# A change to a kernel

A Trainium2 kernel in raw Bass. Each change is traced through the code before it is run; then its result is given, and at the end why.

## The inputs

The reference program's inputs, by name, type and shape:

~~~text
x: float32 [16, 128, 512]
ctx_2048: float32 [16, 128, 512]
L0_xattn_Wq: float32 [512, 128]
L0_xattn_Wkv: float32 [1024, 128]
L0_xattn_Wout: float32 [128, 512]
L0_xattn_bout: float32 [128]
L0_ffn_w_gate: float32 [2048, 512]
L0_ffn_w_up: float32 [2048, 512]
L0_ffn_w_down: float32 [512, 2048]
L1_xattn_Wq: float32 [128, 128]
L1_xattn_bq: float32 [128]
L1_xattn_Wk: float32 [128, 128]
L1_xattn_bk: float32 [128]
L1_xattn_Wv: float32 [128, 128]
L1_xattn_bv: float32 [128]
L1_xattn_Wo: float32 [128, 128]
L1_xattn_bo: float32 [128]
L1_ffn_gate_weight: float32 [32, 512]
L1_ffn_gate_up_proj: float32 [32, 384, 512]
L1_ffn_down_proj: float32 [32, 512, 192]
L1_ffn_similarity: float32 [32, 32]
~~~

## The kernel

This version passes the check below. Parts that the changes do not touch are left out, as marked.

~~~python
import concourse.bass as bass
from concourse import mybir
from contextlib import ExitStack
F32 = mybir.dt.float32
F16 = mybir.dt.float16
BF16 = mybir.dt.bfloat16
U32 = mybir.dt.uint32
I32 = mybir.dt.int32
ACT = mybir.ActivationFunctionType
ALU = mybir.AluOpType
AX = mybir.AxisListType
P = 128
B, S, D = 16, 128, 512
KD = D // P
H = 8
DH0 = 64
DH1 = 16
# ... lines 18 to 27 left out
WS = 64.0
HS = 2.0 ** -10
def block_products(nc, out, pairs, start, stop):
    for n, (a, b) in enumerate(pairs):
        last = nc.tensor.matmul(out, a, b, start=start and n == 0, stop=stop and n == len(pairs) - 1)
    return last
# ... lines 34 to 40 left out
        block = ctx.enter_context(nc.Block())
# ... lines 42 to 58 left out
        def _(act):
            act.wait_ge(step, B + 1)
            act.activation(root[:, :], veps[:, :], ACT.Sqrt).then_inc(rooted, 1)
# ... lines 62 to 66 left out
        block = ctx.enter_context(nc.Block())
        @block.sync
        def _(sp):
            for src, raw, _, _ in items:
                sp.dma_start(raw, src).then_inc(loaded, 16)
            sp.wait_ge(loaded, 16 * len(items))
        @block.gpsimd
        def _(pool):
            pool.wait_ge(loaded, 16 * len(items))
            for _, raw, _, _ in items:
                pool.tensor_scalar(raw, raw, WS, None, ALU.mult).then_inc(scaled, 1)
        @block.scalar
        def _(act):
            for n, (_, raw, hi, _) in enumerate(items):
                act.wait_ge(scaled, n + 1)
                act.activation(hi, raw, ACT.Copy).then_inc(high, 1)
        @block.vector
        def _(dve):
            for n, (_, raw, hi, lo) in enumerate(items):
                dve.wait_ge(high, n + 1)
                dve.tensor_tensor(lo, raw, hi, ALU.subtract)
def prepare_attention(nc, tag, items, consts, ctx_load, pool_sets, vector_sets, stats, mv, rstd, x_in=None):
    with ExitStack() as ctx:
        sem = lambda n: ctx.enter_context(nc.semaphore(tag + n))
# ... lines 91 to 94 left out
        block = ctx.enter_context(nc.Block())
# ... lines 96 to 108 left out
        def _(pool):
            for place, value, _ in pool_sets[:2]:
                pool.memset(place, value).then_inc(zeroed, 1)
            pool.wait_ge(loaded, 16 * len(items))
            for _, raw, _, _ in items:
                pool.tensor_scalar(raw, raw, WS, None, ALU.mult).then_inc(scaled, 1)
            for place, value, _ in pool_sets[2:]:
                pool.memset(place, value).then_inc(zeroed, 1)
# ... lines 117 to 167 left out
def clear(nc, semaphores):
    with nc.Block() as block:
        @block.gpsimd
        def _(pool):
            nc.clear_and_free_semaphores(semaphores)
# ... lines 173 to 176 left out
def need(eng, sem, count):
    if not isinstance(count, int) or count > 0:
        eng.wait_ge(sem, count)
# ... lines 180 to 193 left out
def attention(nc, layer, x_all, stats, mv, rstd, d):
# ... lines 195 to 203 left out
    MR = 64 if L0 else 96
# ... lines 205 to 208 left out
    semaphores = []
    with ExitStack() as ctx:
        sb = lambda n, s, t: ctx.enter_context(nc.sbuf_tensor(f"a{layer}_{n}", s, t))
        sem = lambda n: semaphores.append(nc.alloc_semaphore(name=f"a{layer}_{n}")) or semaphores[-1]
        ps = lambda n, s: ctx.enter_context(nc.psum_tensor(f"a{layer}_{n}", s, F32))
# ... lines 214 to 216 left out
            wo = sb("wo", [P, KD, P], F32)
# ... lines 218 to 224 left out
            w_h, w_l = sb("w_h", [P, 5, P], F16), sb("w_l", [P, 5, P], F16)
            wo = sb("wo", [P, PAIRS, P], F32)
            vecs = sb("vecs", [P, 5], F32)
            bout = vecs[:, 4:5]
            bv = sb("bv", [P, P], F32)
            cos, sin = sb("cos", [P, D], F32), sb("sin", [P, D], F32)
            rot_a, rot_b = sb("rot_a", [P, 2, D], F32), sb("rot_b", [P, 2, D], F32)
            q_st, k_st = sb("q_st", [P, 2, H, D], F16), sb("k_st", [P, 2, H, D], F16)
            scratch = nc.dram_tensor("a1_scratch", (2, 4, P, D), F16, kind="Internal").ap()
        qk_h, qk_l = sb("qk_h", [P, NQK if L0 else 2, D], F16), sb("qk_l", [P, NQK if L0 else 2, D], F16)
# ... lines 235 to 238 left out
        ctx_in = sb("ctx_in", [P, D], F32)
        xn = sb("xn", [P, D], F32)
        xh, xl = sb("xh", [P, D], F16), sb("xl", [P, D], F16)
        ch, cl = sb("ch", [P, D], F16), sb("cl", [P, D], F16)
        negmax = sb("negmax", [P, 2, KD], F32)
        ident32 = sb("ident32", [P, P], F32)
        mask4 = sb("mask4", [KD, KD, P], F32)
        probs = sb("probs", [P, RAWS, KD, D], F32)
        p_h, p_l = sb("p_h", [P, 2, KD, D], F16), sb("p_l", [P, 2, KD, D], F16)
        sums = sb("sums", [P, 2, D], F32)
        plain = sb("plain", [P, 2, D], F32)
        heads_out = sb("heads_out", [P, PAIRS, D], F32)
        ps_max, ps_st, ps_o = ps("ps_max", [P, 2, D]), ps("ps_st", [P, 2, D]), ps("ps_o", [P, 2, D])
        ps_misc, ps_tr = ps("ps_misc", [P, D]), ps("ps_tr", [P, D])
# ... lines 253 to 258 left out
        words = lambda a: a.rearrange("p a k h n -> p (a k h) n").bitcast(U32)
        def first_context(sp):
            sp.dma_start(ctx_in[:, :], d["ctx"][0, :, :]).then_inc(ctx_loaded, 16)
# ... lines 262 to 287 left out
        block = ctx.enter_context(nc.Block())
        FIRST = 6
        def first_bank(t):
            return (ps_misc[:, :], ps_tr[:, :], ps_st[:, 0, :], ps_st[:, 1, :], ps_o[:, 0, :], ps_o[:, 1, :])[t % FIRST]
# ... lines 292 to 314 left out
            def load_context(n):
                src = d["ctx"][n, :, :] if isinstance(n, int) else d["ctx"][bass.ds(n, 1), :, :].rearrange("a p n -> p (a n)")
                sp.dma_start(ctx_in[:, :], src).then_inc(ctx_loaded, 16)
# ... lines 318 to 356 left out
            def split_inputs(n):
                need(pool, in_high, n + 1)
                need(pool, projected, TILES * n)
                pool.tensor_tensor(xl[:, :], xn[:, :], xh[:, :], ALU.subtract)
            def split_context():
                pool.tensor_tensor(cl[:, :], ctx_in[:, :], ch[:, :], ALU.subtract).then_inc(inputs_split, 1)
            def normalise(n, p):
                need(pool, recip, PAIRS * n + p + 1)
                if p == 0:
                    need(pool, out_proj, n)
                pool.tensor_tensor(heads_out[:, p, :], plain[:, p % 2, :], sums[:, p % 2, :], ALU.mult).then_inc(pair_done, 1)
# ... lines 368 to 370 left out
            def rotate(n, m):
                need(pool, rot_step, 4 * n + 2 * m + 2)
                pool.tensor_tensor(rot_a[:, m, :], rot_a[:, m, :], rot_b[:, m, :], ALU.add).then_inc(rotated, 1)
            def rotated_lows(n, m):
                need(pool, evac_high, 2 * n + m + 1)
                pool.tensor_tensor(qk_l[:, m, :], rot_a[:, m, :], qk_h[:, m, :], ALU.subtract).then_inc(lows, 1)
# ... lines 377 to 466 left out
            def transpose_maxima(batch, h):
                g = H * batch[0] + h
                need(pe, maxed, 4 * g + 4)
                need(pe, maxrow, g)
                nc.tensor.transpose(ps_tr[0:KD, 0:P], negmax[:, h % 2, :], ident32[:, :]).then_inc(tposed, 1)
# ... lines 472 to 503 left out
            def project_out(m):
                need(pe, pair_done, PAIRS * (m + 1))
                block_products(nc, ps_misc[:, :], [(wo[:, k, :], heads_out[:, k, :]) for k in range(PAIRS)], True, True).then_inc(out_proj, 1)
# ... lines 507 to 554 left out
            def rotated_high(n, m):
                need(act, rotated, 2 * n + m + 1)
                if m == 0:
                    need(act, stacked, 16 * STACKS * n)
                act.activation(qk_h[:, m, :], rot_a[:, m, :], ACT.Copy).then_inc(evac_high, 1)
# ... lines 560 to 566 left out
            def input_highs(n):
                need(act, normed, n + 1)
                need(act, ctx_loaded, 16 * n + 16)
                need(act, projected, TILES * n)
                act.activation(xh[:, :], xn[:, :], ACT.Copy)
                act.activation(ch[:, :], ctx_in[:, :], ACT.Copy).then_inc(in_high, 1)
            def exponential(batch, h, j):
                g = H * batch[0] + h
                need(act, p_split, KD * (g - RAWS) + j + 1)
                need(act, scores, 4 * g + j + 1)
                act.activation(probs[:, h % RAWS, j, :], ps_st[:, j % 2, :], ACT.Exp, scale=1.0 if L0 else DH1 ** -0.5).then_inc(exped, 1)
# ... lines 578 to 582 left out
            def take_out(n, h):
                if not L0 and h % 2 != 1:
                    return
                u = h if L0 else h // 2
                half = slice(64 * (u % 2), 64 * (u % 2) + 64)
                slot = (u // 2) % 2
                need(act, weighted, KD * (H * n + h) + KD)
                need(act, pair_done, PAIRS * n + u // 2 - 1)
                act.activation(sums[half, slot, :], ps_o[64:128, u % 2, :], ACT.Copy)
                act.activation(plain[half, slot, :], ps_o[0:64, u % 2, :], ACT.Copy).then_inc(o_out, 1)
# ... lines 593 to 629 left out
        def _(dve):
            def norm(n):
                need(dve, inputs_split, n)
                dve.tensor_scalar(xn[:, :], dynamic(x_all, n), dynamic(mv, n)[:, 0:1], dynamic(rstd, n),
                                  ALU.subtract, ALU.mult).then_inc(normed, 1)
            def maxima(batch, h, t):
                g = H * batch[0] + h
                need(dve, max_scores, 4 * g + t + 1)
                if t == 0:
                    need(dve, tposed, g - 1)
                dve.tensor_reduce(negmax[:, h % 2, t:t + 1], ps_max[:, t % 2, :], AX.X, ALU.max, negate=True).then_inc(maxed, 1)
            def maxima_rows(batch, h):
                n, par = batch
                need(dve, tposed, H * n + h + 1)
                dst = (q_hm if L0 else q_st)[MR:MR + KD, par, h, :].rearrange("p (a n) -> p a n", a=KD)
                dve.tensor_tensor(dst, ps_tr[0:KD, 0:P].unsqueeze(1).to_broadcast([KD, KD, P]), mask4[:, :, :], ALU.mult).then_inc(maxrow, 1)
            def tile_work(n, par, t, bank=ps_misc[:, :]):
# ... lines 647 to 656 left out
                if t < 4:
                    m = t // 2
                    need(dve, lows, 2 * n + m - 1)
                    table, dst = (sin, rot_b) if t % 2 else (cos, rot_a)
# ... lines 661 to 665 left out
            def invert(m, p, quarter):
                if quarter == 0:
                    need(dve, o_out, UNITS * m + 2 * p + 2)
                part = sums[:, p % 2, D // 4 * quarter:D // 4 * quarter + D // 4]
                ins = dve.reciprocal(part, part)
                if quarter == 3:
                    ins.then_inc(recip, 1)
            def add_residual(m):
                need(dve, out_proj, m + 1)
                xb = dynamic(x_all, m)
                dve.scalar_tensor_tensor(xb, ps_misc[:, :], bout if not L0 else bout[:, :], xb, ALU.add, ALU.add).then_inc(residual, 1)
                need(dve, residual, m + 1)
                dve.bn_stats(dynamic(stats, m), xb)
# ... lines 679 to 704 left out
            if not L0:
                dve.tensor_scalar(vecs[:, 0:4], vecs[:, 0:4], WS, None, ALU.mult).then_inc(bias_set, 1)
                dve.tensor_scalar(bv[:, :], bv[:, :], WS, None, ALU.mult).then_inc(bias_set, 1)
                dve.wait_ge(bias_set, 2)
# ... lines 709 to 721 left out
    clear(nc, semaphores)
def quantise_weights(nc, wq, means, d):
    N = KD * FF
    with ExitStack() as ctx:
        sb = lambda n, s, t: ctx.enter_context(nc.sbuf_tensor("qw_" + n, s, t))
        sem = lambda n: ctx.enter_context(nc.semaphore("qw_" + n))
# ... lines 728 to 733 left out
        loaded, step, one_set, summed = [sem(f"loaded{n}") for n in range(3)], sem("step"), sem("one_set"), sem("summed")
        block = ctx.enter_context(nc.Block())
        @block.sync
        def _(sp):
            for n, name in enumerate(("wgT", "wuT", "wdT")):
                sp.dma_start(raw[:, n, :].rearrange("p (k n) -> p k n", k=N // d[name].shape[1]),
                             d[name].rearrange("(k p) n -> p k n", p=P)).then_inc(loaded[n], 16)
            for n in range(3):
                sp.wait_ge(loaded[n], 16)
        @block.gpsimd
        def _(pool):
            pool.memset(ones[:, :], 1.0).then_inc(one_set, 1)
        @block.tensor
        def _(pe):
            pe.wait_ge(one_set, 1)
            for n in range(3):
                pe.wait_ge(step, 9 * n + 2)
                nc.tensor.matmul(total[:, n:n + 1], ones[:, :], psum_in[:, n:n + 1], start=True, stop=True).then_inc(summed, 1)
        @block.vector
        def _(dve):
            for n in range(3):
                at = [9 * n]
                def link(ins):
                    at[0] += 1
                    ins.then_inc(step, 1)
                    dve.wait_ge(step, at[0])
                dve.wait_ge(loaded[n], 16)
                w = raw[:, n, :]
                link(dve.tensor_reduce(part[:, n, :], w.rearrange("p (a b) -> p a b", a=P), AX.X, ALU.add, apply_absolute_value=True))
                link(dve.tensor_reduce(psum_in[:, n:n + 1], part[:, n, :], AX.X, ALU.add))
                dve.wait_ge(summed, n + 1)
                link(dve.tensor_scalar(means[:, n:n + 1], total[:, n:n + 1], 1.0 / (D * FF), Q_EPS, ALU.mult, ALU.max))
                link(dve.reciprocal(inv[:, n:n + 1], means[:, n:n + 1]))
                link(dve.tensor_scalar(w, w, inv[:, n:n + 1], 1.0, ALU.mult, ALU.min))
                link(dve.tensor_scalar(w, w, -1.0, MAGIC, ALU.max, ALU.add))
# ... lines 769 to 774 stand in the diff
    CH = (B // G) * NC_
    LAG = 19
    PREPARED_AT = (2, 6, 10, 14)
    HALF = FF // 2
    VECTOR_BLOCKS = (0, 2, 3)
    with ExitStack() as ctx:
        sb = lambda n, s, t: ctx.enter_context(nc.sbuf_tensor("f_" + n, s, t))
        sem = lambda n: ctx.enter_context(nc.semaphore("f_" + n))
        wq = sb("wq", [P, 3, KD * FF], BF16)
        means = sb("means", [P, 3], F32)
        quantise_weights(nc, wq, means, d)
        wg = wq[:, 0, :].rearrange("p (k n) -> p k n", k=KD)
        wu = wq[:, 1, :].rearrange("p (k n) -> p k n", k=KD)
        wd = wq[:, 2, :].rearrange("p (k n) -> p k n", k=NC_)
        had = sb("had", [P, NA, NA * P], F16)
        ones = sb("ones", [P, P], F32)
        ident32 = sb("ident32", [P, P], F32)
        xn = sb("xn", [P, 2, D], F32)
# ... lines 793 to 800 left out
        hh, hl = sb("hh", [P, 2, NC_, G * P], F16), sb("hl", [P, 2, NC_, G * P], F16)
# ... lines 802 to 809 left out
        ps_gu = ctx.enter_context(nc.psum_tensor("f_gu", [P, 2, G * P], F32))
        ps_qT = ctx.enter_context(nc.psum_tensor("f_ps_qT", [P, NC_ // 2, P], BF16))
        ps_misc = ctx.enter_context(nc.psum_tensor("f_misc", [P, D], F32))
        (const_in, const_set, had_set, shifted, normed, amax_step, amax_ready, x_rounded, xq_ready, diag_ready, x_tposed, xT_kept, spread, gs_ready,
         g_done, u_done, gate_scaled, silued, h_ready, paired, butterflied, high_done, low_done, f_done, peaked, peak_step, scale_ready, rounded,
         q_ready, q_tposed, qT_kept, y_done, y_added, nothing_set, lower_cleared) = (sem(n) for n in (
# ... lines 816 to 818 left out
        block = ctx.enter_context(nc.Block())
# ... lines 820 to 828 left out
        def next_tile(n):
            g, at = n // NC_ + 1, n % NC_
# ... lines 831 to 844 left out
        def _(sp):
            sp.dma_start(hb[:, :, :].rearrange("p a n -> p (a n)"), d["had"]).then_inc(const_in, 16)
            sp.dma_start(ident32[:, :], d["ident"]).then_inc(const_in, 16)
            sp.wait_ge(nothing_set, 1)
            for n in range(B):
                lower = y_tok[SEL * P * (B + n):SEL * P * (B + n + 1), :]
                sp.dma_start(lower.rearrange("(p k) (c n) -> p (k c) n", k=SEL, n=P), nothing[:, :].unsqueeze(1).to_broadcast([P, SEL * KD, P])).then_inc(lower_cleared, 16)
            sp.wait_ge(const_in, 32)
            sp.wait_ge(lower_cleared, 16 * B)
# ... lines 854 to 884 left out
        def _(pe):
            def transpose_tokens(k, downs):
# ... lines 887 to 891 left out
                for c in range(KD):
                    last = nc.tensor.transpose(xT[:, c, :], xq[:, k % 2, tokens(c)], ident[:, :])
                last.then_inc(x_tposed, 1)
            def spread_scales(g, downs):
# ... lines 896 to 898 left out
                for t in range(G):
                    last = nc.tensor.matmul(ps_misc[:, tokens(t)], ones[:, :], adiag[:, t, :], start=True, stop=True)
# ... lines 901 to 921 left out
            def transpose_quantised(i, half):
                pe.wait_ge(q_ready, 2 * i + half + 1)
                need(pe, qT_kept, 2 * i + half)
                for c in range(NC_ // 2):
                    at = HALF * half + P * c
                    last = nc.tensor.transpose(ps_qT[:, c, :], q[:, at:at + P], ident[:, :])
                last.then_inc(q_tposed, 1)
            def down(i, half, tiles, spreads):
# ... lines 930 to 934 left out
                last = block_products(nc, ps_misc[:, :], [(qT[:, NA * bb + a, :], wd[:, NB * a + bb, :]) for bb in (2 * half, 2 * half + 1) for a in range(NA)],
# ... lines 936 to 969 left out
            def normalise(k):
                act.wait_ge(shifted, 1)
                need(act, xq_ready, k - 1)
                act.activation(xn[:, k % 2, :], x_all[:, k, :], ACT.Identity, bias=shift[:, k:k + 1], scale=rstd[:, k, :]).then_inc(normed, 1)
# ... lines 974 to 1133 left out
def mixture_of_experts(nc, x_all, mv, rstd, ident, d, y_tok, out):
    T = B
    with ExitStack() as ctx:
        sb = lambda n, s, t: ctx.enter_context(nc.sbuf_tensor("m_" + n, s, t))
# ... lines 1138 to 1142 left out
        rows = nc.dram_tensor("m_rows", (T * P, 2 * D), F16, kind="Internal").ap()
        table = nc.dram_tensor("m_table", (E * CAP, 2), U32, kind="Internal").ap()
# ... lines 1145 to 1153 left out
    n, q, half = e
# ... lines 1155 to 1164 left out
        n, q, half = tile
        need(pool, scattered[q], 16 * SEL * half)
        pool.sem_inc(held, 1)
        at = TOPK * n + first
        pool.tensor_copy(idx_now[:, q, :], slot[:, at:at + SEL] if isinstance(n, int) else slot[:, bass.ds(at, SEL)]).then_inc(set_, 1)
        at = 2 * TOPK * n + 2 * first
# ... lines 1171 to 1179 left out
def route(nc, xT, comb, w8, slot, flags, rows, table, x_all, mv, rstd, ident, d):
    T, K = B, TOPK
    with ExitStack() as ctx:
        sb = lambda n, s, t: ctx.enter_context(nc.sbuf_tensor("r_" + n, s, t))
        sem = lambda n: ctx.enter_context(nc.semaphore("r_" + n))
        held = sem("waits_held")
        gw_h, gw_l = sb("gw_h", [P, KD * E], F16), sb("gw_l", [P, KD * E], F16)
        with nc.sbuf_tensor("r_gw_raw", [P, KD * E], F32) as raw:
            split_weights(nc, "r_", [(d["gate_w"], raw[:, :], gw_h[:, :], gw_l[:, :])])
        ident16 = sb("ident16", [P, P], F16)
        ident32 = sb("ident32", [P, P], F32)
        before = sb("before", [P, P], F32)
# ... lines 1192 to 1200 left out
        normed, high, split, tposed, kept, logit_done, logit_kept = (sem(n) for n in (
            "normed", "high", "split", "tposed", "kept", "logit_done", "logit_kept"))
        row_stored = [sem("row_stored0"), sem("row_stored1")]
        with nc.sbuf_tensor("r_xn", [P, 2, D], F32) as xn, nc.sbuf_tensor("r_xs", [P, 2, 2 * D], F16) as xs, \
                nc.psum_tensor("r_t", [P, 2, 2 * KD, P], F16) as ps_t, nc.psum_tensor("r_l", [P, 2, D], F32) as ps_l, nc.Block() as block:
# ... lines 1206 to 1298 left out
        probs = sb("probs", [P, T, E], F32)
# ... lines 1300 to 1331 left out
            def _(act):
                act.wait_ge(exp_in, 1)
                act.activation(expd[:, :, :], probs[:, :, :], ACT.Exp).then_inc(exp_done, 1)
            @block.gpsimd
            def _(pool):
                pool.wait_ge(slots_made, 1)
                scatter_tokens(pool, slot, places, table, idx_now, tok_now, set_upper, scattered_upper, held, 0)
                pool.wait_ge(slots_made, 2)
                pool.wait_ge(flagged, 1)
                with pool.If(lower_kept(pool, flags) > 0):
                    scatter_tokens(pool, slot, places, table, idx_now, tok_now, set_lower, scattered_lower, held, SEL)
# ... lines 1343 to 1464 left out
        sb = lambda n, s, t: ctx.enter_context(nc.sbuf_tensor("s_" + n, s, t))
        sem = lambda n: ctx.enter_context(nc.semaphore("s_" + n))
# ... lines 1467 to 1482 left out
        ident32 = sb("ident32", [P, P], F32)
# ... lines 1484 to 1489 left out
        block = ctx.enter_context(nc.Block())
# ... lines 1491 to 1710 left out
def combine_tokens(nc, flags, w8, y_tok, x_all, out):
    BUFS = 4
    with ExitStack() as ctx:
        sb = lambda n, s, t: ctx.enter_context(nc.sbuf_tensor("c_" + n, s, t))
        sem = lambda n: ctx.enter_context(nc.semaphore("c_" + n))
# ... lines 1716 to 1718 left out
        block = ctx.enter_context(nc.Block())
# ... lines 1720 to 1736 left out
        def _(dve):
            with dve.If(slots_suffice(dve, flags) > 0):
                def add(n, first, loaded_, partial_, added_):
                    dve.wait_ge(loaded_[n % BUFS], 16 * (n // BUFS) + 16)
                    for k in range(SEL):
                        at = TOPK * n + first + k
# ... lines 1743 to 1753 left out
        def _(act):
            with act.If(slots_suffice(act, flags) > 0):
                for n in range(B):
                    act.wait_ge(added, n + 1)
                    act.dma_start(out[n, :, :], x_all[:, n, :]).then_inc(stored, 16)
                act.wait_ge(stored, 16 * B)
def experts_on_all(nc, flags, xT, comb, x_all, d, out):
    T, TG = B, 4
    U = 2
# ... lines 1763 to 1765 left out
    GU = KD * 2 * DFF
    with ExitStack() as ctx:
        sb = lambda n, s, t: ctx.enter_context(nc.sbuf_tensor("e_" + n, s, t))
        sem = lambda n: ctx.enter_context(nc.semaphore("e_" + n))
        waits_held = sem("waits_held")
        raw = sb("raw", [P, GU + 2 * D], F32)
        w_h, w_l = sb("w_h", [P, U, GU + 2 * D], F16), sb("w_l", [P, U, GU + 2 * D], F16)
# ... lines 1773 to 1775 left out
        ps_gu = ctx.enter_context(nc.psum_tensor("e_gu", [P, 6, D], F32))
# ... lines 1777 to 1781 left out
        block = ctx.enter_context(nc.Block())
# ... lines 1783 to 1818 left out
        def _(pe):
            with pe.If(slots_suffice(pe, flags) < 1):
                pe.sem_inc(y_done, C_Y)
                def gate_up(n, s):
# ... lines 1823 to 1826 left out
                    for m in range(3):
# ... lines 1828 to 1832 left out
                        last = block_products(nc, ps_gu[:, 3 * p + m, :], pairs, True, True)
                    last.then_inc(gu_done, 1)
                def down(n, s):
                    u, p = s // TG, s % 2
                    pe.wait_ge(h_split, n + 1 + C2)
                    for t in range(4):
# ... lines 1839 to 1843 left out
                        block_products(nc, ps_y[:, t % 2, :], pairs, True, True).then_inc(y_done, 1)
# ... lines 1845 to 1853 left out
        def _(act):
            with act.If(slots_suffice(act, flags) < 1):
                def weight_highs(e, u):
# ... lines 1857 to 1859 left out
                    act.activation(w_h[:, u, :], raw[:, :], ACT.Copy, scale=WS).then_inc(highed, 1)
                def turn(it, last):
                    for s in range(NS):
# ... lines 1863 to 1866 left out
                        act.activation(sg[LO, p, 1, :], ps_gu[0:DB, 3 * p + 1, :], ACT.Silu, scale=1 / WS).then_inc(silued, 1)
# ... lines 1868 to 1875 left out
        def _(dve):
            with dve.If(slots_suffice(dve, flags) < 1):
# ... lines 1878 to 1880 left out
                def weight_lows(e, u):
                    dve.wait_ge(highed, e + 1)
                    dve.scalar_tensor_tensor(w_l[:, u, :], raw[:, :], WS, w_h[:, u, :], ALU.mult, ALU.subtract).then_inc(w_split, 1)
                def add(n, s):
                    for t in range(4):
# ... lines 1886 to 1889 left out
                        dve.scalar_tensor_tensor(x_all[:, tile, :], ps_y[:, t % 2, :], w, x_all[:, tile, :], ALU.mult, ALU.add).then_inc(y_added, 1)
                expert = [0]
                def turn(it, last):
                    expert[0] = U * it
                    for s in range(NS):
# ... lines 1895 to 1899 left out
                        dve.scalar_tensor_tensor(h[LO, p, 1, :], ps_gu[LO, 3 * p + 1, :], 1 / WS, sg[LO, p, 1, :], ALU.mult, ALU.mult).then_inc(h_made, 1)
# ... lines 1901 to 1903 left out
                        if s > 0:
                            add(n - 1, s - 1)
                    add(NS * it + NS - 1, NS - 1)
                weight_lows(0, 0)
                with dve.Fori(0, E // U - 1) as it:
                    turn(it, False)
                turn(E // U - 1, True)
def build(nc, d, out):
    with ExitStack() as ctx:
        sb = lambda n, s, t: ctx.enter_context(nc.sbuf_tensor(n, s, t))
        x_all = sb("x_all", [P, B, D], F32)
        stats = sb("stats", [P, B, 6], F32)
        mv = sb("mv", [P, B, 2], F32)
        rstd = sb("rstd", [P, B], F32)
        ident = sb("ident", [P, P], BF16)
        y_tok = nc.dram_tensor("m_y_tok", (2 * SEL * B * P, D), F32, kind="Internal").ap()
        rstd3 = rstd[:, :].unsqueeze(2)
# ... lines 1921 to 1927 stand in the diff
    a = {k: np.asarray(v) for k, v in inp.items()}
    col = lambda v: v.reshape(-1, 1)
    half = DH1 // 2
    swap = np.arange(P).reshape(H, 2, half)[:, ::-1, :].reshape(-1)
    arr = {
        "x": a["x"], "ctx": a["ctx_2048"],
# ... lines 1934 to 1940 stand in the diff
        "sim": a["L1_ffn_similarity"],
    }
    g = a["L1_ffn_gate_up_proj"]
    order = np.concatenate([np.arange(P), np.arange(P, DFF), np.arange(DFF + P, 2 * DFF), np.arange(DFF, DFF + P)])
    arr["guT"] = g[:, order, :].transpose(0, 2, 1)
    arr["dnT"] = a["L1_ffn_down_proj"].transpose(0, 2, 1)
    inv_freq = (1.0 / np.float32(10000.0) ** (np.arange(0, DH1, 2, dtype=np.float32) / np.float32(DH1))).astype(np.float32)
    f = np.arange(D, dtype=np.float32)[:, None] * inv_freq[None, :]
    pos = np.tile(np.concatenate([f, f], axis=-1).T, (H, 1)).astype(np.float64)
    sign = np.tile(np.concatenate([-np.ones(half), np.ones(half)]), H)[:, None]
    arr["cos"] = (np.cos(pos) / WS).astype(np.float32)
    arr["sin"] = (sign * np.sin(pos) / WS).astype(np.float32)
    arr["mask4"] = (np.eye(KD)[:, :, None] * np.ones(P) / WS).astype(np.float32)
    arr["before"] = np.triu(np.ones((P, P), dtype=np.float32), 1)
    arr["ident"] = np.eye(P, dtype=np.float32)
# ... lines 1956 to 1975 left out
~~~

## The check

Each version is built for the chip and then run in the instruction-level simulator with its race detector on. The run must end, and the outputs must be finite and agree with the reference within bounds. A version can fail by a data race, a semaphore race, a deadlock, NaN or inf, wrong values, a read of memory that it has not written, or a refusal by the build. The simulator fills memory that was never written with NaN and refuses most reads of bytes that still belong to an earlier tile.

## Change 1, to the kernel above

~~~diff
--- before.py
+++ after.py
@@ -769,6 +769,385 @@
                 link(dve.tensor_scalar(wq[:, n, :], w, -MAGIC, None, ALU.add))
                 at[0] += 2
                 dve.sem_inc(step, 2)
+def rotary_attention(nc, x_all, stats, mv, rstd, d):
+    STEPS = 32
+    RING = 3
+    AHEAD = 24
+    HG = 4
+    MR = 96
+    M = 2 * DH1
+    NAMES = ["wq1T", "wq1pT", "wk1T", "wk1pT", "wv1T"]
+    GROUPS = 2 * B
+    AT_VALUES, AT_OUT = 3, 26
+    AT_TILES = {16: 0, 18: 1, 20: 2, 22: 3}
+    semaphores = []
+    with ExitStack() as ctx:
+        sb = lambda n, s, t: ctx.enter_context(nc.sbuf_tensor("a1_" + n, s, t))
+        sem = lambda n: semaphores.append(nc.alloc_semaphore(name="a1_" + n)) or semaphores[-1]
+        ps = lambda n, s: ctx.enter_context(nc.psum_tensor("a1_" + n, s, F32))
+        w_h, w_l = sb("w_h", [P, 5, P], F16), sb("w_l", [P, 5, P], F16)
+        w_raw = sb("w_raw", [P, 5, P], F32)
+        wo = sb("wo", [P, 2, P], F32)
+        vecs = sb("vecs", [P, 5], F32)
+        bv = sb("bv", [P, P], F32)
+        cos, sin = sb("cos", [P, D], F32), sb("sin", [P, D], F32)
+        ident32 = sb("ident32", [P, P], F32)
+        rot_a, rot_b = sb("rot_a", [P, 2, D], F32), sb("rot_b", [P, 2, D], F32)
+        qk_h, qk_l = sb("qk_h", [P, 2, D], F16), sb("qk_l", [P, 2, D], F16)
+        q_st, k_st = sb("q_st", [P, RING, H, D], F16), sb("k_st", [P, RING, H, D], F16)
+        values = sb("values", [P, 2, KD, H, M], F32)
+        ctx_in, xn = sb("ctx_in", [P, D], F32), sb("xn", [P, D], F32)
+        xh, xl = sb("xh", [P, D], F16), sb("xl", [P, D], F16)
+        ch, cl = sb("ch", [P, D], F16), sb("cl", [P, D], F16)
+        negmax = sb("negmax", [P, 2, KD * HG], F32)
+        max_rows = sb("max_rows", [KD * HG, 2, P], F16)
+        probs = sb("probs", [P, 3, HG, D], F32)
+        plain = sb("plain", [P, 2, D], F32)
+        compact = sb("compact", [P, 2, HG * D // P], F32)
+        inverse = sb("inverse", [P, 2, D], F32)
+        heads_out = sb("heads_out", [P, 2, D], F32)
+        halves_d = nc.dram_tensor("a1_dram_halves", (2, 4, P, D), F16, kind="Internal").ap()
+        sums_d = nc.dram_tensor("a1_dram_sums", (2, HG, D), F32, kind="Internal").ap()
+        inverse_d = nc.dram_tensor("a1_dram_inverse", (2, HG, D), F32, kind="Internal").ap()
+        ps_max, ps_st, ps_o = ps("ps_max", [P, 2, D]), ps("ps_st", [P, 2, D]), ps("ps_o", [P, 2, D])
+        ps_misc, ps_tr = ps("ps_misc", [P, D]), ps("ps_tr", [P, D])
+        (ctx_loaded, bias_set, normed, in_high, inputs_split, projected, rot_step, rotated, evac_high, lows, spilled, stacked, ring_set, ones_set,
+         max_scores, maxed, tposed, maxrow, rows_in, scores, exped, v_sum, weighted, kept, sums_out, compact_in, recip, inverse_out, inverse_in,
+         normalised, out_proj, residual) = (sem(n) for n in (
+             "ctx_loaded bias_set normed in_high inputs_split projected rot_step rotated evac_high lows spilled stacked ring_set ones_set "
+             "max_scores maxed tposed maxrow rows_in scores exped v_sum weighted kept sums_out compact_in recip inverse_out inverse_in "
+             "normalised out_proj residual").split())
+        words = lambda a: a.rearrange("p a h n -> p (a h) n").bitcast(U32)
+        def first_context(sp):
+            sp.dma_start(ctx_in[:, :], d["ctx"][0, :, :]).then_inc(ctx_loaded, 16)
+        prepare_attention(
+            nc, "a1_", [(d[n], w_raw[:, k, :], w_h[:, k, :], w_l[:, k, :]) for k, n in enumerate(NAMES)],
+            [(ident32[:, :], d["ident"]), (wo[:, :, :], d["wo1T"].rearrange("(k p) n -> p k n", p=P)), (cos[:, :], d["cos"]), (sin[:, :], d["sin"]),
+             (bv[:, :], d["bv1"].to_broadcast([P, P]))]
+            + [(vecs[:, n:n + 1], d[name]) for n, name in enumerate(["bq1", "bq1p", "bk1", "bk1p", "bo1"])],
+            first_context,
+            [(words(k_st[:, 0:2, :, :]), 0, 0), (values[:, :, :, :, DH1:M].rearrange("p a k h n -> p (a k h) n"), WS, 0), (inverse[:, :, :], 0.0, 0)],
+            [(words(q_st[:, 0:2, :, :]), 0, 0), (words(k_st[MR:MR + KD, 0:2, :, :]), 0x54005400, 1)], stats, mv, rstd[:, :, 0])
+        block = ctx.enter_context(nc.Block())
+        def first_bank(i):
+            return (ps_misc[:, :], ps_tr[:, :], ps_st[:, 0, :], ps_st[:, 1, :], ps_o[:, 0, :], ps_o[:, 1, :])[i % 6]
+        @block.sync
+        def _(sp):
+            def load_context(n):
+                need(sp, inputs_split, n)
+                sp.dma_start(ctx_in[:, :], d["ctx"][n, :, :]).then_inc(ctx_loaded, 16)
+            def spill(n, m):
+                need(sp, lows, 2 * n + m + 1)
+                need(sp, stacked, 96 * (n - 2) + 48 * m + 48)
+                sp.dma_start(halves_d[n % 2, 2 * m, :, :], qk_h[:, m, :]).then_inc(spilled, 16)
+                sp.dma_start(halves_d[n % 2, 2 * m + 1, :, :], qk_l[:, m, :]).then_inc(spilled, 16)
+            def stack(n, m):
+                if n == 2 and m == 0:
+                    sp.wait_ge(ring_set, 2)
+                need(sp, scores, STEPS * (n - RING + 1))
+                need(sp, spilled, 64 * n + 32 * m + 32)
+                dst, order = ((q_st, (0, 1, 0)), (k_st, (0, 0, 1)))[m]
+                for r, half in enumerate(order):
+                    sp.dma_start(dst[DH1 * r:DH1 * r + DH1, n % RING, :, :],
+                                 halves_d[n % 2, 2 * m + half, :, :].rearrange("(h c) n -> c h n", c=DH1)).then_inc(stacked, 16)
+            def place_maxima(g):
+                n, heads = g // 2, slice(HG * (g % 2), HG * (g % 2) + HG)
+                sp.wait_ge(maxrow, g + 1)
+                for a in range(KD):
+                    sp.dma_start(q_st[MR + a:MR + a + 1, n % RING, heads, P * a:P * a + P],
+                                 max_rows[HG * a:HG * a + HG, g % 2, :]).then_inc(rows_in, 16)
+            def store_sums(g):
+                sp.wait_ge(kept, g + 1)
+                need(sp, compact_in, 16 * (g - 1))
+                for hh in range(HG):
+                    at = M * hh + DH1
+                    sp.dma_start(sums_d[g % 2, hh:hh + 1, :], plain[at:at + 1, g % 2, :]).then_inc(sums_out, 16)
+            def load_compact(g):
+                sp.wait_ge(sums_out, 16 * HG * (g + 1))
+                need(sp, inverse_out, 16 * (g - 1))
+                sp.dma_start(compact[:, g % 2, :], sums_d[g % 2, :, :].rearrange("h (p n) -> (h p) n", n=HG * D // P)).then_inc(compact_in, 16)
+            def store_inverse(g):
+                sp.wait_ge(recip, g + 1)
+                need(sp, inverse_in, 16 * HG * (g - 1))
+                sp.dma_start(inverse_d[g % 2, :, :].rearrange("h (p n) -> (h p) n", n=HG * D // P), compact[:, g % 2, :]).then_inc(inverse_out, 16)
+            def spread_inverse(g):
+                sp.wait_ge(inverse_out, 16 * (g + 1))
+                need(sp, normalised, g - 1)
+                for hh in range(HG):
+                    sp.dma_start(inverse[M * hh:M * hh + DH1, g % 2, :], inverse_d[g % 2, hh:hh + 1, :].to_broadcast([DH1, D])).then_inc(inverse_in, 16)
+            def halves(n):
+                for m in range(2):
+                    spill(n, m)
+                for m in range(2):
+                    stack(n, m)
+            load_context(1)
+            halves(0)
+            place_maxima(0)
+            load_context(2)
+            halves(1)
+            for n in range(B):
+                for g in (2 * n, 2 * n + 1):
+                    late = g % 2 == 1
+                    if g > 0:
+                        store_sums(g - 1)
+                        load_compact(g - 1)
+                    if g + 1 < GROUPS:
+                        place_maxima(g + 1)
+                    if late and n + 2 < B:
+                        spill(n + 2, 0)
+                    if g > 0:
+                        store_inverse(g - 1)
+                        spread_inverse(g - 1)
+                    if not late and 0 < n and n + 2 < B:
+                        load_context(n + 2)
+                    if late and n + 2 < B:
+                        stack(n + 2, 0)
+                        spill(n + 2, 1)
+                        stack(n + 2, 1)
+            store_sums(GROUPS - 1)
+            load_compact(GROUPS - 1)
+            store_inverse(GROUPS - 1)
+            spread_inverse(GROUPS - 1)
+            sp.wait_ge(ctx_loaded, 16 * B)
+            sp.wait_ge(stacked, 96 * B)
+            sp.wait_ge(rows_in, 16 * KD * GROUPS)
+            sp.wait_ge(inverse_in, 16 * HG * GROUPS)
+        @block.gpsimd
+        def _(pool):
+            def split_inputs(n):
+                need(pool, in_high, n + 1)
+                need(pool, projected, 5 * n)
+                pool.tensor_tensor(xl[:, :], xn[:, :], xh[:, :], ALU.subtract)
+                pool.tensor_tensor(cl[:, :], ctx_in[:, :], ch[:, :], ALU.subtract).then_inc(inputs_split, 1)
+            def rotate(n, m):
+                need(pool, rot_step, 4 * n + 2 * m + 2)
+                pool.tensor_tensor(rot_a[:, m, :], rot_a[:, m, :], rot_b[:, m, :], ALU.add).then_inc(rotated, 1)
+            def rotated_lows(n, m):
+                need(pool, evac_high, 2 * n + m + 1)
+                need(pool, spilled, 64 * (n - 1) + 32 * m + 32)
+                pool.tensor_tensor(qk_l[:, m, :], rot_a[:, m, :], qk_h[:, m, :], ALU.subtract).then_inc(lows, 1)
+            def normalise(g):
+                pool.wait_ge(inverse_in, 16 * HG * (g + 1))
+                need(pool, out_proj, g // 2)
+                pool.tensor_tensor(heads_out[:, g % 2, :], plain[:, g % 2, :], inverse[:, g % 2, :], ALU.mult).then_inc(normalised, 1)
+            split_inputs(0)
+            for m in range(2):
+                rotate(0, m)
+                rotated_lows(0, m)
+            split_inputs(1)
+            pool.memset(words(q_st[:, 2:3, :, :]), 0).then_inc(ring_set, 1)
+            pool.memset(words(k_st[:, 2:3, :, :]), 0).then_inc(ring_set, 1)
+            for m in range(2):
+                rotate(1, m)
+                rotated_lows(1, m)
+            for n in range(B):
+                if n + 2 < B:
+                    split_inputs(n + 2)
+                if n > 0:
+                    normalise(2 * n - 1)
+                if n + 2 < B:
+                    for m in range(2):
+                        rotate(n + 2, m)
+                        rotated_lows(n + 2, m)
+                normalise(2 * n)
+            normalise(GROUPS - 1)
+        @block.tensor
+        def _(pe):
+            def project(n, t, bank):
+                need(pe, inputs_split, n + 1)
+                if t < 4:
+                    a, al = (xh, xl) if t < 2 else (ch, cl)
+                    last = block_products(nc, bank, [(w_h[:, t, :], a[:, :]), (w_h[:, t, :], al[:, :]), (w_l[:, t, :], a[:, :])], True, True)
+                else:
+                    for m in range(KD):
+                        c = slice(P * m, P * m + P)
+                        last = block_products(nc, bank[:, c], [(ch[:, c], w_h[:, 4, :]), (ch[:, c], w_l[:, 4, :]), (cl[:, c], w_h[:, 4, :])],
+                                              True, True)
+                last.then_inc(projected, 1)
+            def max_product(i):
+                n, g, t, hh = i // STEPS, i // 16, i % 16 // HG, i % HG
+                if i % STEPS == 0:
+                    pe.wait_ge(stacked, 96 * (n + 1))
+                need(pe, maxed, i - 1)
+                h = HG * (g % 2) + hh
+                nc.tensor.matmul(ps_max[:, i % 2, :], q_st[0:MR, n % RING, h, P * t:P * t + P], k_st[0:MR, n % RING, h, :],
+                                 start=True, stop=True).then_inc(max_scores, 1)
+            def transpose_maxima(g):
+                pe.wait_ge(maxed, 16 * g + 16)
+                need(pe, maxrow, g)
+                nc.tensor.transpose(ps_tr[0:KD * HG, 0:P], negmax[:, g % 2, :], ident32[:, :]).then_inc(tposed, 1)
+            def max_step(i):
+                max_product(i)
+                if i % 16 == 15:
+                    transpose_maxima(i // 16)
+            def score_product(s):
+                n, g, j, hh = s // STEPS, s // 16, s % 16 // HG, s % HG
+                if s % 16 == 0:
+                    pe.wait_ge(rows_in, 16 * KD * (g + 1))
+                if s == 2 * STEPS:
+                    pe.wait_ge(ones_set, 1)
+                need(pe, exped, s - 1)
+                h = HG * (g % 2) + hh
+                nc.tensor.matmul(ps_st[:, s % 2, :], k_st[0:MR + KD, n % RING, h, P * j:P * j + P], q_st[0:MR + KD, n % RING, h, :],
+                                 start=True, stop=True).then_inc(scores, 1)
+            def weigh_values(a):
+                n, g, j = a // 8, a // KD, a % KD
+                pe.wait_ge(exped, HG * a + HG)
+                if j == 0:
+                    need(pe, kept, g - 1)
+                    pe.wait_ge(v_sum, n + 1)
+                for hh in range(HG):
+                    h = HG * (g % 2) + hh
+                    last = nc.tensor.matmul(ps_o[M * hh:M * hh + M, g % 2, :], values[:, n % 2, j, h, :], probs[:, a % 3, hh, :],
+                                            start=j == 0, stop=j == KD - 1)
+                last.then_inc(weighted, 1)
+            def project_out(n):
+                pe.wait_ge(normalised, 2 * n + 2)
+                block_products(nc, ps_misc[:, :], [(wo[:, k, :], heads_out[:, k, :]) for k in range(2)], True, True).then_inc(out_proj, 1)
+            for t in range(5):
+                project(0, t, first_bank(t))
+            for t in range(4):
+                if t > 0:
+                    pe.wait_ge(rot_step, t)
+                project(1, t, first_bank(5 + t))
+            for i in range(AHEAD):
+                if i == 0:
+                    pe.wait_ge(rot_step, 8)
+                    pe.wait_ge(v_sum, 1)
+                max_step(i)
+            for s in range(STEPS * B):
+                n, r = s // STEPS, s % STEPS
+                score_product(s)
+                if s + AHEAD < STEPS * B:
+                    max_step(s + AHEAD)
+                if s % HG == 1 and s > HG:
+                    weigh_values(s // HG - 1)
+                if r == AT_VALUES and n + 1 < B:
+                    need(pe, residual, n - 1)
+                    project(n + 1, 4, ps_misc[:, :])
+                if r in AT_TILES and n + 2 < B:
+                    t = AT_TILES[r]
+                    if t == 0:
+                        pe.wait_ge(v_sum, n + 2)
+                    else:
+                        pe.wait_ge(rot_step, 4 * (n + 2) + t)
+                    project(n + 2, t, ps_misc[:, :])
+                if r == AT_OUT and n > 0:
+                    pe.wait_ge(rot_step, 4 * min(B, n + 3))
+                    pe.wait_ge(v_sum, min(B, n + 2))
+                    need(pe, residual, n - 1)
+                    project_out(n - 1)
+            weigh_values(STEPS * B // HG - 1)
+            pe.wait_ge(residual, B - 1)
+            project_out(B - 1)
+        @block.scalar
+        def _(act):
+            def input_highs(n):
+                need(act, normed, n + 1)
+                need(act, ctx_loaded, 16 * n + 16)
+                need(act, projected, 5 * n)
+                act.activation(xh[:, :], xn[:, :], ACT.Copy)
+                act.activation(ch[:, :], ctx_in[:, :], ACT.Copy).then_inc(in_high, 1)
+            def rotated_high(n, m):
+                need(act, rotated, 2 * n + m + 1)
+                need(act, spilled, 64 * (n - 1) + 32 * m + 32)
+                act.activation(qk_h[:, m, :], rot_a[:, m, :], ACT.Copy).then_inc(evac_high, 1)
+            def exponential(s):
+                need(act, scores, s + 1)
+                need(act, weighted, s // HG - 2)
+                act.activation(probs[:, s // HG % 3, s % HG, :], ps_st[:, s % 2, :], ACT.Exp, scale=DH1 ** -0.5).then_inc(exped, 1)
+            def take_out(g):
+                act.wait_ge(weighted, KD * g + KD)
+                need(act, normalised, g - 1)
+                act.activation(plain[:, g % 2, :], ps_o[:, g % 2, :], ACT.Copy).then_inc(kept, 1)
+            input_highs(0)
+            rotated_high(0, 0)
+            rotated_high(0, 1)
+            input_highs(1)
+            rotated_high(1, 0)
+            rotated_high(1, 1)
+            for s in range(STEPS * B):
+                n, r = s // STEPS, s % STEPS
+                exponential(s)
+                if s % 16 == 3 and s > 16:
+                    take_out(s // 16 - 1)
+                if r == 8 and n + 2 < B:
+                    input_highs(n + 2)
+                if r in (21, 25) and n + 2 < B:
+                    rotated_high(n + 2, r == 25)
+            take_out(GROUPS - 1)
+        @block.vector
+        def _(dve):
+            def norm(n):
+                need(dve, inputs_split, n)
+                dve.tensor_scalar(xn[:, :], x_all[:, n, :], mv[:, n, 0:1], rstd[:, n, :], ALU.subtract, ALU.mult).then_inc(normed, 1)
+            def rotation_part(n, t, bank):
+                m = t // 2
+                dve.wait_ge(projected, 5 * n + t + 1 if n < 2 else 5 * n + t + 1)
+                need(dve, lows, 2 * n + m - 1)
+                table, dst = (sin, rot_b) if t % 2 else (cos, rot_a)
+                dve.scalar_tensor_tensor(dst[:, m, :], bank, vecs[:, t:t + 1], table[:, :], ALU.add, ALU.mult).then_inc(rot_step, 1)
+            def add_bias(n, bank):
+                dve.wait_ge(projected, 5 * n + 5)
+                need(dve, weighted, 8 * (n - 1))
+                dve.tensor_tensor(values[:, n % 2, :, :, 0:DH1], bank.rearrange("p (k h d) -> p k h d", k=KD, h=H),
+                                  bv[:, :].rearrange("p (h d) -> p h d", h=H).unsqueeze(1).to_broadcast([P, KD, H, DH1]), ALU.add).then_inc(v_sum, 1)
+            def maxima(i):
+                g = i // 16
+                dve.wait_ge(max_scores, i + 1)
+                if i % 16 == 0:
+                    need(dve, tposed, g - 1)
+                dve.tensor_reduce(negmax[:, g % 2, i % 16:i % 16 + 1], ps_max[:, i % 2, :], AX.X, ALU.max, negate=True).then_inc(maxed, 1)
+            def keep_rows(g):
+                dve.wait_ge(tposed, g + 1)
+                need(dve, rows_in, 16 * KD * (g - 1))
+                dve.tensor_scalar(max_rows[:, g % 2, :], ps_tr[0:KD * HG, 0:P], 1 / WS, None, ALU.mult).then_inc(maxrow, 1)
+            def max_step(i):
+                if i % 16 == 2 and i > 16:
+                    keep_rows(i // 16 - 1)
+                maxima(i)
+            def invert(g):
+                dve.wait_ge(compact_in, 16 * (g + 1))
+                dve.reciprocal(compact[:, g % 2, :], compact[:, g % 2, :]).then_inc(recip, 1)
+            def add_residual(n):
+                dve.wait_ge(out_proj, n + 1)
+                xb = x_all[:, n, :]
+                dve.scalar_tensor_tensor(xb, ps_misc[:, :], vecs[:, 4:5], xb, ALU.add, ALU.add).then_inc(residual, 1)
+                dve.wait_ge(residual, n + 1)
+                dve.bn_stats(stats[:, n, :], xb)
+            norm(0)
+            dve.tensor_scalar(vecs[:, 0:4], vecs[:, 0:4], WS, None, ALU.mult).then_inc(bias_set, 1)
+            dve.tensor_scalar(bv[:, :], bv[:, :], WS, None, ALU.mult).then_inc(bias_set, 1)
+            dve.wait_ge(bias_set, 2)
+            for t in range(4):
+                rotation_part(0, t, first_bank(t))
+            add_bias(0, first_bank(4))
+            norm(1)
+            for t in range(4):
+                rotation_part(1, t, first_bank(5 + t))
+            dve.wait_ge(ring_set, 2)
+            dve.memset(words(k_st[MR:MR + KD, 2:3, :, :]), 0x54005400).then_inc(ones_set, 1)
+            for i in range(AHEAD):
+                max_step(i)
+            for s in range(STEPS * B):
+                n, r = s // STEPS, s % STEPS
+                if s + AHEAD < STEPS * B:
+                    max_step(s + AHEAD)
+                elif s + AHEAD == STEPS * B + 2:
+                    keep_rows(GROUPS - 1)
+                if s % 16 == 10 and s > 16:
+                    invert(s // 16 - 1)
+                if r == AT_VALUES + 1 and n + 1 < B:
+                    add_bias(n + 1, ps_misc[:, :])
+                if r == 5 and n + 2 < B:
+                    norm(n + 2)
+                if r - 1 in AT_TILES and n + 2 < B:
+                    rotation_part(n + 2, AT_TILES[r - 1], ps_misc[:, :])
+                if r == AT_OUT + 1 and n > 0:
+                    add_residual(n - 1)
+            invert(GROUPS - 1)
+            add_residual(B - 1)
+    clear(nc, semaphores)
 def ternary_ffn(nc, x_all, stats, mv, rstd, ident, d, y_tok):
     G = 4
     NA, NB = 4, 4
@@ -1921,7 +2300,7 @@
         attention(nc, 0, x_all, stats, mv, rstd3, d)
         layer_norm_scales(nc, "ln1_", stats, mv, rstd)
         ternary_ffn(nc, x_all, stats, mv, rstd3, ident, d, y_tok)
-        attention(nc, 1, x_all, stats, mv, rstd3, d)
+        rotary_attention(nc, x_all, stats, mv, rstd3, d)
         layer_norm_scales(nc, "ln3_", stats, mv, rstd)
         mixture_of_experts(nc, x_all, mv, rstd3, ident, d, y_tok, out)
 def host_layout(np, inp):
@@ -1934,7 +2313,7 @@
         "wq0T": a["L0_xattn_Wq"].T, "wkv0T": a["L0_xattn_Wkv"].T, "wout0T": a["L0_xattn_Wout"].T, "bout0": col(a["L0_xattn_bout"]),
         "wgT": a["L0_ffn_w_gate"].T, "wuT": a["L0_ffn_w_up"].T, "wdT": a["L0_ffn_w_down"].T,
         "wq1T": a["L1_xattn_Wq"].T, "wq1pT": a["L1_xattn_Wq"][swap].T, "wk1T": a["L1_xattn_Wk"].T, "wk1pT": a["L1_xattn_Wk"][swap].T,
-        "wv1T": a["L1_xattn_Wv"].T, "wo1T": a["L1_xattn_Wo"].T.reshape(H // 2, 1, 2 * DH1, P).repeat(2, axis=1).reshape(2 * P, P),
+        "wv1T": a["L1_xattn_Wv"].T, "wo1T": np.concatenate([a["L1_xattn_Wo"].T.reshape(H, DH1, P), np.zeros((H, DH1, P), np.float32)], axis=1).reshape(2 * P, P),
         "bq1": col(a["L1_xattn_bq"]), "bq1p": col(a["L1_xattn_bq"][swap]), "bk1": col(a["L1_xattn_bk"]), "bk1p": col(a["L1_xattn_bk"][swap]),
         "bv1": a["L1_xattn_bv"].reshape(1, -1), "bo1": col(a["L1_xattn_bo"]),
         "gate_w": a["L1_ffn_gate_weight"].T.reshape(KD, P, E).transpose(1, 0, 2).reshape(P, KD * E),
~~~

### Trace

1. The hunks in order.
- Hunk 1 adds `rotary_attention`: three-slot `q_st`/`k_st`, `probs` with 3 slots, `ps_max`/`ps_st`/`ps_o`/`ps_misc`/`ps_tr`, DRAM `halves_d`, `sums_d`, `inverse_d`, and 32 semaphores, among them `spilled`, `stacked`, `rows_in`, `inverse_in`.
- Hunk 2 calls it for layer 1.
- Hunk 3 lays out `wo1T` as 16 weight rows and 16 zero rows per head.

2. Space. PSUM takes 2+2+2+1+1 = 8 banks, which is exactly full. In SBUF the large tensors are `q_st`+`k_st` 49152 bytes, `probs` 24576, `values` 8192 and `rot_a`+`rot_b` 8192. With the rest the function takes near 127 KB, beside `x_all` at 32 KB. The limit is about 208 KiB, so there is ample room.

3. Operands. `ps_o[M * hh:M * hh + M, ...]` starts at partitions 0, 32, 64, 96, one quadrant each. The Trainium skill's PSUM page says `first_mm` clears per bank and quadrant, so the four `start=j == 0` groups in one bank stay separate. `max_rows` is F16 in SBUF, and no narrow write goes to PSUM. `place_maxima` pairs a `[1, 4, 128]` destination with a `[4, 128]` source. Both hold 512 elements, but whether the builder accepts unequal ranks is not shown.

4. Values. Rows DH1..M of each head's output hold WS times the sum, and rows 0..15 hold 64 times the weighted values, so the ratio is right. `inverse` is zeroed, then rows `M*hh` to `M*hh+DH1` are filled. Rows 16..31 give 0 and meet zero weights. The maxima rows are scaled 1/64 and meet 0x5400 = 64.0 in `k_st`. Slot 2 gets its zeros and ones behind `ring_set` and `ones_set`.

5. Prologue banks. `project(1, t, first_bank(5 + t))` uses banks 5, 0, 1, 2 of the list. t=1 waits `rot_step` 1, t=2 waits 2, t=3 waits 3, so each bank has been read first. Before products start, PE waits `rot_step` 8 and `v_sum` 1. `ps_misc` at r=3 waits `residual` n-1, which covers `project_out(n-2)`.

6. Does the pipeline deadlock? The tight spot is s=40: ACT blocks in `input_highs(3)` on `ctx_loaded` 64. `load_context(3)` on SP follows `spread_inverse(1)`, which needs `recip` 2 from `invert(1)` at DVE s=42. PE at s=42 needs `exped` 41, which s=0..40 supply. `max_product(66)` runs, then `keep_rows(3)` before `maxima(66)`, and SP's `place_maxima(3)` passes. `kept` 2 came at s=35. `invert(1)` runs, so ACT is released. PE's wait for `stacked` 288 at s=40 (i=64) follows `stack(2, 1)`, issued after `invert(0)` at s=26. No cycle.

7. Ring reuse. `stack(n+2)` writes slot (n-1)%3 after `scores` 32n, the end of batch n-1. `probs` slot a%3 waits `weighted` a-2. `values` waits `weighted` 8(n-1). `plain` waits `normalised` g-1, which implies `inverse_in` and therefore the sums DMA of g-2. All close.

8. Completion counts of the DMAs on one semaphore. `stacked`: `stack(0,0)` and `stack(0,1)` give 96 together, and PE waits 96. `halves(1)` comes behind `place_maxima(0)`, whose `maxrow` follows that wait. Each later batch is likewise behind a `maxrow` that follows the preceding full wait. `rows_in`: `keep_rows(1)` stands at i=34, after `maxima(33)`, which follows PE's `score_product(9)`, past the wait for 64. `place_maxima(1)` therefore cannot mix its counts with those of group 0. Both are clean.

9. `spilled` in `halves(0)`. Order on SP: `spill(0,0)` starts 2 DMAs (+32), `spill(0,1)` starts 2 more (+32), and only then does `stack(0,0)` wait `need(sp, spilled, 64 * n + 32 * m + 32)` = 32. Does something hold `spill(0,1)` until the first two have landed? It waits `lows` 2 and `stacked` 96·(−2)+48+48 = −96, which is skipped. `lows` 2 comes from `rotated_lows(0,1)`, whose `spilled` count is −64+32+32 = 0, also skipped. `rotated_high(0,1)` has the same 0. Nothing orders them. So four DMAs, worth 64, can be in flight while a wait for 32 stands.

10. Is 32 still proof of `spill(0,0)`? The Trainium skill's DMA page says that completion is not FIFO per issuing engine, and that two DMAs in flight on one semaphore let the later one's partial increments fill the earlier count. So 32 may be made of pieces of all four. `stack(0,0)` would then read `halves_d[0, 0]` or `[0, 1]` before it is written. The same value 32 is awaited by ACT in `rotated_high(1,0)` and by Pool in `rotated_lows(1,0)`, which overwrite `qk_h[:, 0]` and `qk_l[:, 0]` that the first DMAs may still be reading. `halves(1)` repeats it with 96 against 128.

11. Steady state of `spilled`: `spill(n+2,0)`, `stack(n+2,0)`, then `spill(n+2,1)`. The wait inside `stack` stands between, so later batches are clean. Only the prologue is exposed there.

12. `inverse_in`. `spread_inverse(1)` waits `inverse_out` 32 and `need(sp, normalised, 0)`, skipped; `store_inverse(1)` waits `inverse_in` 0, skipped. Pool's `normalise(0)` waits 64 and may not have passed, since `kept` 2, `recip` 2 and `lows` 6 do not depend on it. Unless `inverse_out` 32 already shows those of g=0 landed, the four DMAs of g=1 can therefore help satisfy the wait for g=0. For later g the wait on `normalised` g-1 covers only g-2, so the overlap recurs on the same condition. It is met later than step 9.

13. Forecast. The first weakness met is `stack(0,0)` waiting for 32 of `spilled` with 64 issued, on every schedule structurally; the data hazard follows from it. A race detector that judges waits by which increments can meet them should report it as a semaphore race. `inverse_in` ranks second, and the unequal ranks in `place_maxima` are a smaller build risk. A pass would need the detector to treat DMAs of one queue as finishing in order.

Verdict before the run: it fails with a semaphore race (chance of passing: 24 in 100).

### Result

The version failed with a semaphore race.

~~~text
SemaphoreRace: SP (I-10717) waits for semaphore $164 a1_spilled >= 32, which can be met by SP (I-10711) (incremented it to 16), SP (I-10712) (incremented it to 32) and also by SP (I-10714) (incremented it to 48), SP (I-10715) (incremented it to 64): on hardware the wait may pass after either.
~~~

## Trying a fix

Steps 9 and 10 found it: I-10717 is `stack(0, 0)`, whose `a1_spilled >= 32` also admits I-10714 and I-10715 of `spill(0, 1)`. `halves` must interleave both helpers. Against step 12's possible `inverse_in` overlap `store_inverse` gets a full wait; `spill`'s half-batch `stacked` count is rounded up likewise.

~~~diff
--- before.py
+++ after.py
@@ -839,5 +839,5 @@
             def spill(n, m):
                 need(sp, lows, 2 * n + m + 1)
-                need(sp, stacked, 96 * (n - 2) + 48 * m + 48)
+                need(sp, stacked, 96 * (n - 1))
                 sp.dma_start(halves_d[n % 2, 2 * m, :, :], qk_h[:, m, :]).then_inc(spilled, 16)
                 sp.dma_start(halves_d[n % 2, 2 * m + 1, :, :], qk_l[:, m, :]).then_inc(spilled, 16)
@@ -869,5 +869,5 @@
             def store_inverse(g):
                 sp.wait_ge(recip, g + 1)
-                need(sp, inverse_in, 16 * HG * (g - 1))
+                need(sp, inverse_in, 16 * HG * g)
                 sp.dma_start(inverse_d[g % 2, :, :].rearrange("h (p n) -> (h p) n", n=HG * D // P), compact[:, g % 2, :]).then_inc(inverse_out, 16)
             def spread_inverse(g):
@@ -879,5 +879,4 @@
                 for m in range(2):
                     spill(n, m)
-                for m in range(2):
                     stack(n, m)
             load_context(1)
~~~

Each spill pair now follows a wait that counted all earlier spills, so 32 and 96 have one meaning on SP, ACT and Pool. Each `inverse_in` group likewise starts after the previous group landed. The new SP waits depend only on DMAs already issued, so they add no cycle, and no space changes. What could remain is a wrong value or a hazard in a left-out helper that the first message hid. Chance of passing: 80 in 100.

The patched version passed the check.

The run confirms that the build holds and the wait for 32 is no longer reported; no chip ran the patched version. The patch cures the fault, giving up overlap in `halves` and between `store_inverse(g)` and `spread_inverse(g - 1)`. "`halves` must interleave both helpers" is too strong: one semaphore per m would also do. No run tested the `inverse_in` or `stacked` hunk alone, so neither is proven needed for the check. The old `stacked` count was no fault like the one in `spilled`: for n of 2 or more, `spill(n, m)` comes behind `place_maxima(2n - 2)`, whose `maxrow` follows PE's wait for `stacked` 96n, so both the old and the new count are already met there, and for n below 2 both are skipped.

## Why change 1 failed

The deciding rule is on the Trainium skill's DMA page: DMAs of one issuing engine do not complete in order, and two in flight on one semaphore can fill each other's count. A DMA increment outside the count is harmless only if ordered after the wait or after the counted increments, or if another wait already covers the counted ones. These waits are new with the change.

A chip could be harmed (not run): `stack(0, 0)` could read `halves_d` before its data lands, and `qk_h` or `qk_l` could be overwritten while still being read.

The trace in hindsight. The forecast was right, and step 9 decided it. Step 12's overlap does not occur, neither for g = 1 nor, as in "so the overlap recurs", for later g. For even g = 2n, n from 1 to 13, `spill(n + 2, 0)` precedes `spread_inverse(2n)` and waits for `lows` that Pool gives only after `normalise(2n - 1)`, so those are ordered. For odd g, and for g = 28 and 30, as for every g, `spread_inverse(g)` waits for the full count of `store_inverse(g)`, which SP issued behind `spread_inverse(g - 1)` on the same 16 engines; by the DMA page each engine's increment lands only after its earlier writes, so these groups are ordered too. No run reported `inverse_in`, and the failing run reported only `spilled`. Step 3's doubt about unequal ranks in `place_maxima` was a guess about the builder; the failing version was built and reached the race report, and the patched version passed, so it is settled.

To carry over. When several DMAs share a completion semaphore, add up everything that may be issued before each wait passes, also when another engine does the waiting. If that total exceeds the awaited count, the count does not prove which data landed, unless the extra DMAs are issued only after the counted ones have landed or another wait already covers the counted ones.
